# A change to a kernel

A Trainium2 kernel in raw Bass. Each change is traced through the code before it is run; then its result is given, and at the end why.

## The inputs

From the reference program:

~~~python
kernel_name = 'mk_xattn_seq_d1_seqx_r4_4a12cb'
~~~

The reference program's inputs, by name, type and shape:

~~~text
x: float32 [4, 512, 320]
ctx_2048: float32 [4, 512, 512]
fside_Bx4x4_0: float32 [4, 4, 4]
L0_xattn_w_q: float32 [320, 320]
L0_xattn_w_k: float32 [512, 320]
L0_xattn_w_v: float32 [512, 320]
L0_xattn_w_k_ip: float32 [512, 320]
L0_xattn_w_v_ip: float32 [512, 320]
L0_xattn_w_out: float32 [320, 320]
L0_xattn_b_out: float32 [320]
~~~

## The kernel

This version passes the check below. Parts that the changes do not touch are left out, as marked.

~~~python
import concourse.bass as bass
from concourse import mybir
from contextlib import ExitStack
def cross_attention_kernel(
    nc: bass.Bass,
    x: bass.AP,
    x_t: bass.AP,
    ctx_t: bass.AP,
    ctx_ip_t: bass.AP,
    bbox: bass.AP,
    w_q: bass.AP,
    w_k: bass.AP,
    w_v: bass.AP,
    w_k_ip: bass.AP,
    w_v_ip: bass.AP,
    w_out: bass.AP,
    b_out: bass.AP,
    grid: bass.AP,
    eye: bass.AP,
    out: bass.AP,
):
    fp32 = mybir.dt.float32
    bf16 = mybir.dt.bfloat16
    ALU = mybir.AluOpType
    ACT = mybir.ActivationFunctionType
    AX = mybir.AxisListType
    B, S, D = x.shape
    C = ctx_t.shape[1]
    H, DH, NIP = 20, D // 20, 8
    T = ctx_t.shape[2] - NIP
    NEG = -10000.0
    GH = 4
    NG = H // GH
    NT = 4
    QT, KT = S // NT, T // NT
    HT = 128 // DH
    NC = C // 128
    TILES = [(t, min(128, D - 128 * t)) for t in range((D + 127) // 128)]
    ND = len(TILES)
    PAIRS = [(0, 0), (1, 0), (2, 0), (0, 1), (1, 1), (0, 2), (1, 2)]
    SR = DH * len(PAIRS)
    STEPS, SLOTS = NG * NT, GH
    UNITS = STEPS * SLOTS
    LEAD = 6
    SCALE = float(DH) ** -0.5
    PLAN = {
        (0, 1): ("pt", 0), (0, 3): ("q", 0), (1, 1): ("pt", 1), (1, 3): ("k", 0),
        (2, 1): ("mt", 1), (2, 2): ("oip", 0), (2, 3): ("ips", 1), (3, 0): ("oip", 1), (3, 2): ("q", 1),
        (4, 1): ("oip", 2), (4, 3): ("k", 1), (5, 2): ("f", 0), (6, 1): ("mt", 2), (6, 2): ("f", 1),
        (6, 3): ("ips", 2), (7, 1): ("qk", 2), (8, 2): ("f", 2), (9, 1): ("v", 0), (10, 1): ("mt", 3),
        (10, 3): ("ips", 3), (11, 1): ("v", 1), (13, 1): ("v", 2), (14, 1): ("mt", 4),
        (14, 3): ("ips", 4), (15, 1): ("v", 3), (18, 1): ("mt", 0), (18, 3): ("ips", 0),
        (19, 3): ("f", 3),
    }
    FIRST = {(0, 1): ("kip", 0), (3, 3): ("vip", 0), (4, 1): ("ips_first", 0)}
    NEXT = ("q", "k", "qk", "v")
    LAST = ("pt", "oip", "f")
    PROLOGUE = ([("q", 0), ("k", 0), ("q", 1), ("k", 1), ("qk", 2)] + [("v", i) for i in range(NT)]
                + [("mt", 0)])
    EPILOGUE = ([("pt", 0), ("pt", 1)] + [("oip", i) for i in range(ND)]
                + [("f", i) for i in range(NT)])
    PROJ = [("q", 0), ("k", 0), ("q", 1), ("k", 1), ("qk", 2)]
    NP = len(PROJ)
    PROJ_OF = [(0, 1), (2, 3), (4,)]
    def plan(has_last, has_next):
        def kept(task):
            if task[0] in NEXT or task in (("mt", 0), ("ips", 0)):
                return has_next
            return has_last or task[0] not in LAST
        kept_tasks = {at: task for at, task in PLAN.items() if kept(task)}
        if not has_last:
            kept_tasks.update(FIRST)
            kept_tasks[5, 2] = kept_tasks.pop((2, 3))
        return kept_tasks
    def batch_of(task, b):
        if task[0] in NEXT or task in (("mt", 0), ("ips", 0)):
            return b + 1
        return b - 1 if task[0] in LAST else b
    class Turns:
        def __init__(self, tasks, half, odd):
            self.place = {task: n for n, task in enumerate(tasks)}
            self.half, self.odd, self.count = half, odd, len(tasks)
        def has(self, task):
            return task in self.place
        def bank(self, task):
            return (self.place[task] + self.odd) % 2
        def uses(self, task):
            return self.half + (self.place[task] + self.odd) // 2
        def done(self, task):
            return self.half * 2 + self.odd + self.place[task] + 1
    N0 = len(PROLOGUE)
    N1 = len(plan(False, True))
    NB = len(PLAN)
    assert NB % 2 == 0
    def turns(b, has_last, has_next):
        tasks = [plan(has_last, has_next)[at] for at in sorted(plan(has_last, has_next))]
        if not has_last:
            return Turns(tasks, N0 // 2, N0 % 2)
        return Turns(tasks, (N0 + N1) // 2 + (b - 1) * (NB // 2), (N0 + N1) % 2)
    PRO = Turns(PROLOGUE, 0, 0)
    before_end = N0 + N1 + (B - 2) * NB + len(plan(True, False))
    EPI = Turns(EPILOGUE, before_end // 2, before_end % 2)
    ctx = ExitStack()
    with ctx:
        def sb(name, shape, dt=fp32):
            return ctx.enter_context(nc.sbuf_tensor(name, shape, dt))
        def pb(name):
            return ctx.enter_context(nc.psum_tensor(name, [128, 512], fp32))
        def sem(name):
            return ctx.enter_context(nc.semaphore(name))
# ... lines 111 to 121 left out
        qst = sb("qst", [128, H, S], bf16)
        kst = sb("kst", [128, H, T], bf16)
# ... lines 124 to 129 left out
        P = sb("P", [KT, 2, GH, S])
        og = sb("og", [128, 2, S])
        num = sb("num", [128, ND, S])
        den = sb("den", [128, ND, S])
        oT = sb("oT", [128, ND, S])
        xres = sb("xres", [128, NT, D])
        ob = sb("ob", [128, NT, D])
        cipT = sb("cipT", [128, NC, B * NIP])
        kipr = sb("kipr", [128, ND, B * NIP])
        kipp = sb("kipp", [128, 3, ND, B * NIP], bf16)
        kipst = sb("kipst", [SR, H, B * NIP], bf16)
# ... lines 141 to 143 left out
        ips = sb("ips", [128, NT, H * NIP])
# ... lines 145 to 151 left out
        anyin = sb("anyin", [128, B * NT])
        mask = sb("mask", [128, B, NT, NIP])
        parts_d = nc.dram_tensor("parts_scratch", [NP, 3, 128, S], bf16, kind="Internal").ap()
        kip_d = nc.dram_tensor("kip_scratch", [3, ND, 128, B * NIP], bf16, kind="Internal").ap()
        vip_d = nc.dram_tensor("vip_scratch", [B * NIP, D], fp32, kind="Internal").ap()
        og_d = nc.dram_tensor("og_scratch", [NG, GH, 2, DH, S], fp32, kind="Internal").ap()
        st_bank = [pb(f"st_bank{i}") for i in range(2)]
        mx_bank = [pb(f"mx_bank{i}") for i in range(2)]
        pv_bank = [pb(f"pv_bank{i}") for i in range(2)]
# ... lines 161 to 165 left out
        zeroed_v, zeroed_p, idb_made = sem("zeroed_v"), sem("zeroed_p"), sem("idb_made")
        work_done = sem("work_done")
        work_free = [sem(f"work_free{i}") for i in range(2)]
# ... lines 169 to 177 left out
        st_done, exp_done, pv_done = sem("st_done"), sem("exp_done"), sem("pv_done")
        og_made, og_out = sem("og_made"), sem("og_out")
        placed = [sem(f"placed{t}") for t in range(ND)]
        den_inv, normed = sem("den_inv"), sem("normed")
        kip_first, kip_step, kip_parts, kip_out, kip_in = (sem("kip_first"), sem("kip_step"),
                                                           sem("kip_parts"), sem("kip_out"), sem("kip_in"))
        vip_out, vblocks_in, vb_made = sem("vip_out"), sem("vblocks_in"), sem("vb_made")
# ... lines 185 to 192 left out
        def _(sp):
            def load_x(b):
                for t, rows in TILES:
                    sp.dma_start(xT[0:rows, t, :], x_t[b, 128 * t:128 * t + rows]).then_inc(x_in, 16)
            def load_ctx(b):
                sp.dma_start(cT[:, :, :], ctx_t[b].rearrange("(c p) n -> p c n", p=128)).then_inc(c_in, 16)
            def store_parts(i, b):
                sp.wait_ge(parts_made, NP * b + i + 1)
                if not (isinstance(b, int) and b == 0):
                    sp.wait_ge(stacked[i // 2], 16 * 2 * len(PAIRS) * b)
                sp.dma_start(parts_d[i].rearrange("i r s -> r i s"), parts[:, i]).then_inc(parts_out[i], 16)
            def fill_stacks(t, b, units_done):
                for i in PROJ_OF[t]:
                    sp.wait_ge(parts_out[i], 16 * (b + 1))
                if units_done is None:
                    sp.wait_ge(zeroed_v, 6)
                else:
                    sp.wait_ge(st_done, units_done)
                rows = TILES[t][1]
                for kind, stack, width in ((0, qst, S), (1, kst, T)):
                    tile, r = (2 * t + kind, 0) if rows == 128 else (NP - 1, kind * rows)
                    for slot, pair in enumerate(PAIRS):
                        sp.dma_start(
                            stack[slot * DH:(slot + 1) * DH, t * HT:t * HT + rows // DH, :],
                            parts_d[tile, pair[kind], r:r + rows, 0:width].rearrange("(h d) s -> d h s", d=DH),
                        ).then_inc(stacked[t], 16)
            def put_maxima(n, g, tn):
                sp.wait_ge(work_free[tn.bank(("mt", g))], tn.uses(("mt", g)) + 1)
                for i in range(3):
                    sp.dma_start(qst[SR + i:SR + i + 1, g * GH:(g + 1) * GH, :].rearrange("o h s -> o (h s)"),
                                 mT[i * GH * NT:(i + 1) * GH * NT, :]).then_inc(m_rows, 16)
            def place_output(b, g, tn=None):
                n = NG * b + g
                sp.wait_ge(og_made, n + 1)
                if g == 0 and tn.has(("oip", 2)):
                    sp.wait_ge(work_free[tn.bank(("oip", 2))], tn.uses(("oip", 2)) + 1)
                sp.dma_start(og_d[g].rearrange("j c d s -> (j c d) s"), og[:, g % 2]).then_inc(og_out, 16)
                sp.wait_ge(og_out, 16 * (n + 1))
                t, r = g // 2, (g % 2) * GH * DH
                for c, dst in ((0, num), (1, den)):
                    for j in range(1):
                        sp.dma_start(dst[r:r + GH * DH, t, :], og_d[g, :, c]).then_inc(placed[t], 16)
            def load_residual(b):
                sp.dma_start(xres[:, :, :], x[b].rearrange("(n p) d -> p n d", p=QT)).then_inc(xres_in, 16)
            def store_output(b, i, tn):
                sp.wait_ge(work_free[tn.bank(("f", i))], tn.uses(("f", i)) + 1)
                sp.dma_start(out[b, i * QT:(i + 1) * QT], ob[:, i]).then_inc(stored, 16)
            def store_image_prompt(tn):
                sp.wait_ge(kip_parts, 1)
                for i in range(3):
                    for t, rows in TILES:
                        sp.dma_start(kip_d[i, t, 0:rows], kipp[0:rows, i, t]).then_inc(kip_out, 16)
                sp.wait_ge(kip_out, 16 * 3 * ND)
                for slot, pair in enumerate(PAIRS):
                    for t, rows in TILES:
                        sp.dma_start(kipst[slot * DH:(slot + 1) * DH, t * HT:t * HT + rows // DH, :],
                                     kip_d[pair[1], t, 0:rows].rearrange("(h d) m -> d h m", d=DH)).then_inc(kip_in, 16)
                sp.wait_ge(work_free[tn.bank(("vip", 0))], tn.uses(("vip", 0)) + 1)
                sp.dma_start(vip_d, vips[:, :]).then_inc(vip_out, 16)
            def lay_blocks():
                sp.wait_ge(vip_out, 16)
                sp.wait_ge(zeroed_p, 2)
                for h in range(H):
                    t, r = h // HT, h % (2 * HT) * NIP
                    sp.dma_start(vblocks[r:r + NIP, :, t, h % HT * DH:(h % HT + 1) * DH],
                                 vip_d.rearrange("(b k) c -> k b c", k=NIP)[:, :, h * DH:(h + 1) * DH]).then_inc(vblocks_in, 16)
            def iteration(b, has_last, has_next):
                tn = turns(b, has_last, has_next)
                for s in range(STEPS):
                    if s == 0 and has_last:
                        place_output(b - 1, NG - 1)
                    if s == 1 and has_last:
                        store_parts(4, b)
                        fill_stacks(2, b, UNITS * b)
                    if s == 1 and not has_last:
                        store_image_prompt(tn)
                    if s % 4 == 3 and (has_next or s < STEPS - 1):
                        put_maxima(0, (s + 1) // 4 % NG, tn)
                    if s == 4:
                        if not has_last:
                            lay_blocks()
                    if s == 4 and has_next:
                        store_parts(0, b + 1)
                        store_parts(1, b + 1)
                    if s == 10 and has_last:
                        for i in range(NT - 1):
                            store_output(b - 1, i, tn)
                    if s == 8 and has_next:
                        store_parts(2, b + 1)
                        store_parts(3, b + 1)
                        fill_stacks(0, b + 1, UNITS * b + 32)
                    if s == 8 and has_next and not (isinstance(b, int) and b == B - 2):
                        sp.wait_ge(work_done, tn.done(("qk", 2)))
                        load_x(b + 2)
                    if s % 4 == 2 and s > 4:
                        place_output(b, s // 4 - 1, tn)
                    if s == 16 and has_next:
                        fill_stacks(1, b + 1, UNITS * b + 64)
                        if not (isinstance(b, int) and b == B - 2):
                            sp.wait_ge(work_done, tn.done(("v", NT - 1)))
                            load_ctx(b + 2)
                if has_last:
                    store_output(b - 1, NT - 1, tn)
                load_residual(b)
            load_x(0)
            sp.dma_start(wq[:, 0:2, :], w_q[0:256].rearrange("(t p) d -> p t d", p=128)).then_inc(wq_in, 16)
            sp.dma_start(wq[0:TILES[-1][1], ND - 1, :], w_q[256:D]).then_inc(wq_in, 16)
            load_ctx(0)
            sp.dma_start(idf[:, :], eye).then_inc(eye_in, 16)
# ... lines 302 to 305 left out
            for i in range(2, NP):
                store_parts(i, 0)
            fill_stacks(1, 0, None)
            fill_stacks(2, 0, None)
            sp.wait_ge(work_done, PRO.done(("v", NT - 1)))
            put_maxima(0, 0, PRO)
            load_x(1)
            load_ctx(1)
            for t, rows in TILES:
                sp.dma_start(wo[0:rows, t, :], w_out[128 * t:128 * t + rows]).then_inc(wo_in, 16)
            sp.dma_start(bias[:, :], b_out.unsqueeze(0).broadcast_to([128, D])).then_inc(bias_in, 16)
            iteration(0, False, True)
            for b in range(1, B - 1):
                iteration(b, True, True)
            iteration(B - 1, True, False)
            place_output(B - 1, NG - 1)
            for i in range(NT):
                store_output(B - 1, i, EPI)
            sp.wait_ge(stored, 16 * NT * B)
            for t in range(ND):
                sp.wait_ge(stacked[t], 16 * 2 * len(PAIRS) * B)
        @block.tensor
        def _(pe):
            def taken(task, tn):
                pe.wait_ge(work_free[tn.bank(task)], tn.uses(task) + 1)
            def task(which, b, tn):
                kind, i = which
# ... lines 333 to 359 left out
                elif kind == "mt":
                    pe.wait_ge(m_parts, NG * b + i + 1)
                    last = nc.tensor.transpose(bank[:, :].bitcast(bf16)[0:3 * GH * NT, 0:128], mparts[:, :], idb[:, :])
                elif kind in ("ips", "ips_first"):
                    if kind == "ips_first":
                        pe.wait_ge(kip_in, 16 * ND * len(PAIRS))
                    for n in range(NT):
                        for j in range(GH):
                            h = i * GH + j
# ... lines 369 to 372 left out
                elif kind == "pt":
                    pe.wait_ge(ip_probs, b + 1)
                    cols = min(128, H * NIP - 128 * i)
                    for n in range(NT):
# ... lines 377 to 406 left out
            def st(b, s, j):
                g, kt = s // NT, s % NT
                h = g * GH + j
                i = UNITS * b + s * SLOTS + j
                if kt == 0 and j == 0:
                    pe.wait_ge(m_rows, 48 * (NG * b + g + 1))
                if not (isinstance(i, int) and i < 2):
                    pe.wait_ge(exp_done, i - 1)
                nc.tensor.matmul(st_bank[j % 2][0:KT, :], kst[:, h, kt * KT:(kt + 1) * KT], qst[:, h, :],
                                 start=True, stop=True).then_inc(st_done, 1)
            def mx(b, u, j):
                g, n = u // NT, u % NT
                h = g * GH + j
                i = UNITS * b + u * SLOTS + j
                if n == 0 and j == 0 and g % 2 == 0:
                    pe.wait_ge(stacked[g // 2], 16 * 2 * len(PAIRS) * (b + 1))
                if not (isinstance(i, int) and i < 2):
                    pe.wait_ge(mx_read, i - 1)
                nc.tensor.matmul(mx_bank[j % 2][:, 0:T], qst[0:SR, h, n * QT:(n + 1) * QT], kst[0:SR, h, :],
                                 start=True, stop=True).then_inc(mx_done, 1)
# ... lines 427 to 438 left out
            def iteration(b, has_last, has_next):
                tn = turns(b, has_last, has_next)
                tasks = plan(has_last, has_next)
                for s in range(STEPS):
                    for j in range(SLOTS):
                        st(b, s, j)
                        u = s + LEAD
                        if u < STEPS:
                            mx(b, u, j)
                        elif has_next:
                            mx(b + 1, u - STEPS, j)
                        if (s, j) in tasks:
                            which = tasks[s, j]
                            task(which, batch_of(which, b), tn)
                        if j == 1 and s > 0:
                            pv(b, s - 1)
                pv(b, STEPS - 1)
            pe.wait_ge(zeroed_v, 4)
            pe.wait_ge(wq_in, 32)
            for which in PROLOGUE:
                if which == ("k", 0):
                    pe.wait_ge(wk_in, 16)
                if which == ("v", 0):
                    pe.wait_ge(wv_in, 16)
                if which[0] == "v":
                    for j in range(SLOTS):
                        mx(0, which[1], j)
                if which == ("mt", 0):
                    pe.wait_ge(idb_made, 1)
                task(which, 0, PRO)
            pe.wait_ge(wo_in, 16 * ND)
            for u in range(NT, LEAD):
                for j in range(SLOTS):
# ... lines 472 to 480 left out
            def copy_out(dst, src, which, tn):
                nc.scalar.activation(dst, src, ACT.Copy).then_inc(work_free[tn.bank(which)], 1)
            def task(which, b, tn):
                kind, i = which
                if kind in ("oip", "f"):
                    return
                bank = work[tn.bank(which)]
                act.wait_ge(work_done, tn.done(which))
                if which in PROJ:
                    n = PROJ.index(which)
                    if not (isinstance(b, int) and b == 0):
                        act.wait_ge(parts_out[n], 16 * b)
                    nc.scalar.activation(parts[:, n, 0, :], bank[:, :], ACT.Copy).then_inc(first_part, 1)
                elif kind == "v":
                    if i == 0 and not (isinstance(b, int) and b == 0):
                        act.wait_ge(values_made, NG * b)
                    copy_out(vst[:, i, :], bank[0:KT, 0:D], which, tn)
                elif kind == "mt":
                    n = NG * b + i
                    if not (isinstance(n, int) and n == 0):
                        act.wait_ge(m_rows, 48 * n)
                    copy_out(mT[:, :], bank[:, :].bitcast(bf16)[0:3 * GH * NT, 0:128], which, tn)
                elif kind in ("ips", "ips_first"):
                    if not (isinstance(b, int) and b == 0):
                        act.wait_ge(ip_masked, b)
                    nc.scalar.activation(ips[:, :, i * GH * NIP:(i + 1) * GH * NIP],
                                         bank[:, 0:NT * GH * NIP].rearrange("p (n c) -> p n c", n=NT),
                                         ACT.Copy, scale=SCALE).then_inc(work_free[tn.bank(which)], 1)
                elif kind == "pt":
                    cols = min(128, H * NIP - 128 * i)
                    copy_out(pT[0:cols, i, :], bank[0:cols, :], which, tn)
                elif kind == "kip":
                    for t, rows in TILES:
                        nc.scalar.activation(kipp[0:rows, 0, t], bank[0:rows, t * B * NIP:(t + 1) * B * NIP],
                                             ACT.Copy).then_inc(kip_first, 1)
                elif kind == "vip":
                    copy_out(vips[:, :], bank[0:B * NIP, 0:D], which, tn)
            def exp(b, s, j):
                i = UNITS * b + s * SLOTS + j
                act.wait_ge(st_done, i + 1)
                step = STEPS * b + s
                if j == 0 and not (isinstance(step, int) and step < 2):
                    act.wait_ge(pv_done, step - 1)
                nc.scalar.activation(P[:, s % 2, j, :], st_bank[j % 2][0:KT, :], ACT.Exp,
                                     scale=SCALE).then_inc(exp_done, 1)
            def take_output(b, g):
                n = NG * b + g
                act.wait_ge(pv_done, NT * (n + 1))
                earlier = n - {0: 1, 1: 3}.get(g, 2)
                if not (isinstance(earlier, int) and earlier < 0):
                    act.wait_ge(og_out, 16 * (earlier + 1))
                nc.scalar.activation(og[:, g % 2, :], pv_bank[g % 2][:, :], ACT.Copy).then_inc(og_made, 1)
            def iteration(b, has_last, has_next):
                tn = turns(b, has_last, has_next)
                tasks = plan(has_last, has_next)
                for s in range(STEPS):
                    for j in range(SLOTS):
                        exp(b, s, j)
                        if (s, j) in tasks:
                            which = tasks[s, j]
                            task(which, batch_of(which, b), tn)
                        if j == 2 and s > 0 and s % NT == 0:
                            take_output(b, s // NT - 1)
                        if (s, j) == (1, 2) and not has_last:
                            act.wait_ge(work_done, tn.done(("kip", 0)))
                            act.dma_start(wip[:, :, :], w_v_ip.rearrange("(c p) d -> p c d", p=128)).then_inc(wip_in, 16)
                        if (s, j) == (17, 0):
                            act.wait_ge(ip_shifted, b + 1)
                            nc.scalar.activation(ipp[:, :, :], ipp[:, :, :], ACT.Exp).then_inc(ip_exp, 1)
                take_output(b, NG - 1)
# ... lines 551 to 565 left out
        def _(dve):
            def task(which, b, tn):
                kind, i = which
                if kind not in ("q", "k", "qk", "oip", "f", "kip"):
                    return
                bank = work[tn.bank(which)]
                free = work_free[tn.bank(which)]
                if which in PROJ:
                    p = PROJ.index(which)
                    n = NP * b + p
                    dve.wait_ge(first_part, n + 1)
                    if not (isinstance(n, int) and n < 2):
                        dve.wait_ge(parts_made, n if p == 0 else n - 1)
                    nc.vector.tensor_tensor(resid[:, p % 2, :], bank[:, :], parts[:, p, 0, :],
                                            ALU.subtract).then_inc(free, 1)
                    dve.wait_ge(free, tn.uses(which) + 1)
                    nc.vector.tensor_copy(parts[:, p, 1, :], resid[:, p % 2, :]).then_inc(second_part, 1)
                elif kind == "oip":
                    rows = TILES[i][1]
                    dve.wait_ge(work_done, tn.done(which))
                    dve.wait_ge(normed, ND * b + i + 1)
                    nc.vector.tensor_tensor(oT[0:rows, i, :], bank[0:rows, :], num[0:rows, i, :],
                                            ALU.add).then_inc(free, 1)
                elif kind == "f":
                    dve.wait_ge(work_done, tn.done(which))
                    if i == 0:
                        dve.wait_ge(res_made, b + 1)
                        if not (isinstance(b, int) and b == 0):
                            dve.wait_ge(stored, 16 * NT * b)
                    nc.vector.tensor_tensor(ob[:, i, :], bank[:, 0:D], xres[:, i, :], ALU.add).then_inc(free, 1)
                elif kind == "kip":
                    w = B * NIP
                    dve.wait_ge(kip_first, ND)
                    for t, rows in TILES:
                        nc.vector.tensor_tensor(kipr[0:rows, t], bank[0:rows, t * w:(t + 1) * w],
                                                kipp[0:rows, 0, t], ALU.subtract).then_inc(kip_step, 1)
                    dve.wait_ge(kip_step, ND)
                    for t, rows in TILES:
                        nc.vector.tensor_copy(kipp[0:rows, 1, t], kipr[0:rows, t]).then_inc(kip_step, 1)
                    dve.wait_ge(kip_step, 2 * ND)
                    for t, rows in TILES:
                        last = nc.vector.tensor_tensor(kipp[0:rows, 2, t], kipr[0:rows, t], kipp[0:rows, 1, t], ALU.subtract)
                        if t < ND - 1:
                            last.then_inc(kip_step, 1)
                    last.then_inc(kip_parts, 1)
                    dve.wait_ge(kip_parts, 1)
                    nc.vector.memset(kipr[0:1, 0, 0:1], 0.0).then_inc(free, 1)
            def row_max(b, u, j):
                n = u % NT
                i = UNITS * b + u * SLOTS + j
                dve.wait_ge(mx_done, i + 1)
                nc.vector.tensor_reduce(mrow[:, j * NT + n:j * NT + n + 1], mx_bank[j % 2][:, 0:T],
                                        axis=AX.X, op=ALU.max).then_inc(mx_read, 1)
            def cut_maxima(b, g):
                n = NG * b + g
                w = GH * NT
                dve.wait_ge(mx_read, UNITS * b + (g + 1) * NT * SLOTS)
                nc.vector.tensor_scalar(mparts[:, 0:w], mrow[:, :], -1.0, None, ALU.mult).then_inc(m_step, 1)
                dve.wait_ge(m_step, 3 * n + 1)
                nc.vector.scalar_tensor_tensor(out=mres[:, :], in0=mrow[:, :], scalar=-1.0, in1=mparts[:, 0:w],
                                               op0=ALU.mult, op1=ALU.subtract).then_inc(m_step, 1)
                dve.wait_ge(m_step, 3 * n + 2)
                nc.vector.tensor_copy(mparts[:, w:2 * w], mres[:, :]).then_inc(m_step, 1)
                dve.wait_ge(m_step, 3 * n + 3)
                nc.vector.tensor_tensor(mparts[:, 2 * w:3 * w], mres[:, :], mparts[:, w:2 * w],
                                        ALU.subtract).then_inc(m_parts, 1)
            def invert_den(b, t, n):
                rows = TILES[t][1]
                if n == 0:
                    dve.wait_ge(placed[t], (b + 1) * (64 if t < 2 else 32))
                part = den[0:rows, t, n * QT:(n + 1) * QT]
                nc.vector.reciprocal(part, part).then_inc(den_inv, 1)
            def iteration(b, has_last, has_next):
                tn = turns(b, has_last, has_next)
                tasks = plan(has_last, has_next)
                for s in range(STEPS):
                    for j in range(SLOTS):
                        u = s + LEAD
                        if u < STEPS:
                            row_max(b, u, j)
                        elif has_next:
                            row_max(b + 1, u - STEPS, j)
                        if j == SLOTS - 1 and s % NT == 1:
                            if u < STEPS:
                                cut_maxima(b, u // NT)
                            elif has_next:
                                cut_maxima(b + 1, u // NT - NG)
                        if (s, j) in tasks:
                            which = tasks[s, j]
                            task(which, batch_of(which, b), tn)
                        if j == 0 and s in (1, 2) and has_last:
                            invert_den(b - 1, 2, 2 * s - 2)
                            invert_den(b - 1, 2, 2 * s - 1)
                        if j == 2 and s in (11, 12):
                            invert_den(b, 0, 2 * s - 22)
                            invert_den(b, 0, 2 * s - 21)
                        if (s, j) == (16, 0):
                            dve.wait_ge(ip_masked, b + 1)
                            nc.vector.tensor_reduce(ipmax[:, :], ipp[:, :, :].rearrange("p n (h k) -> p (n h) k", k=NIP),
                                                    axis=AX.X, op=ALU.max).then_inc(ip_max, 1)
                        if s == 19:
                            invert_den(b, 1, j)
                        if (s, j) == (18, 0):
                            dve.wait_ge(ip_exp, b + 1)
                            nc.vector.tensor_reduce(ipden[:, :], ipp[:, :, :].rearrange("p n (h k) -> p (n h) k", k=NIP),
                                                    axis=AX.X, op=ALU.add).then_inc(ip_step, 1)
                            dve.wait_ge(ip_step, b + 1)
                            nc.vector.reciprocal(ipden[:, :], ipden[:, :]).then_inc(ip_inv, 1)
            for padded in (xT, wq, wo, oT):
                nc.vector.memset(padded[TILES[-1][1]:128, ND - 1, :], 0.0).then_inc(zeroed_v, 1)
            nc.vector.memset(qst[96:128, :, :].rearrange("p h s -> p (h s)"), 0.0).then_inc(zeroed_v, 1)
            nc.vector.memset(kst[96:128, :, :].rearrange("p h s -> p (h s)"), 1.0).then_inc(zeroed_v, 1)
            for which in PROLOGUE:
                if which[0] == "v":
                    for j in range(SLOTS):
                        row_max(0, which[1], j)
                if which == ("v", 0):
                    dve.wait_ge(eye_in, 16)
                    nc.vector.tensor_copy(idb[:, :], idf[:, :]).then_inc(idb_made, 1)
                if which == ("mt", 0):
                    cut_maxima(0, 0)
# ... lines 687 to 705 left out
            mask_rows = mask[:, :, :, :].rearrange("p b n k -> p (b n) k")
            nc.vector.tensor_scalar(mask_rows[:, :, 4:8], inside, 1.0, -NEG, ALU.subtract, ALU.mult).then_inc(mask_made, 1)
            dve.wait_ge(box_step, 4 * B + 4)
            nc.vector.tensor_scalar(mask_rows[:, :, 0:4], anyin[:, :].unsqueeze(2).broadcast_to([128, B * NT, 4]),
                                    NEG, None, ALU.mult).then_inc(mask_made, 1)
            iteration(0, False, True)
            for b in range(1, B - 1):
                iteration(b, True, True)
            iteration(B - 1, True, False)
            for n in range(NT):
                invert_den(B - 1, 2, n)
            for which in EPILOGUE:
                task(which, B - 1, EPI)
        @block.gpsimd
        def _(pool):
            def cut(p, b, tn):
                n = NP * b + p
                pool.wait_ge(second_part, n + 1)
                if not (isinstance(b, int) and b == 0):
                    pool.wait_ge(parts_out[p], 16 * b)
                nc.gpsimd.tensor_tensor(out=parts[:, p, 2, :], in0=resid[:, p % 2, :], in1=parts[:, p, 1, :],
                                        op=ALU.subtract).then_inc(parts_made, 1)
            def lay_values(b, g, tn):
                if g == 0:
                    for i in (NT - 2, NT - 1):
                        pool.wait_ge(work_free[tn.bank(("v", i))], tn.uses(("v", i)) + 1)
                if not (isinstance(b, int) and b == 0):
                    pool.wait_ge(pv_done, STEPS * (b - 1) + NT * (g + 1))
                nc.gpsimd.tensor_copy(
                    vaug[:, :, g * GH:(g + 1) * GH, 0:DH],
                    vst[:, :, g * GH * DH:(g + 1) * GH * DH].rearrange("p n (h d) -> p n h d", d=DH)).then_inc(values_made, 1)
            def normalise(b, t):
                rows = TILES[t][1]
                pool.wait_ge(den_inv, NT * (ND * b + t + 1))
                nc.gpsimd.tensor_tensor(out=num[0:rows, t], in0=num[0:rows, t], in1=den[0:rows, t],
                                        op=ALU.mult).then_inc(normed, 1)
            def add_bias(b):
                pool.wait_ge(xres_in, 16 * (b + 1))
                nc.gpsimd.tensor_tensor(out=xres[:, :, :], in0=xres[:, :, :],
                                        in1=bias[:, :].unsqueeze(1).broadcast_to([128, NT, D]),
                                        op=ALU.add).then_inc(res_made, 1)
            heads = ipp[:, :, :].rearrange("p n (h k) -> p (n h) k", k=NIP)
            def mask_scores(b, tn):
                pool.wait_ge(work_free[tn.bank(("ips", 4))], tn.uses(("ips", 4)) + 1)
                if tn.has(("pt", 1)):
                    pool.wait_ge(work_done, tn.done(("pt", 1)))
                for n in range(NT):
                    last = nc.gpsimd.tensor_tensor(
                        out=ipp[:, n].rearrange("p (h k) -> p h k", k=NIP),
                        in0=ips[:, n].rearrange("p (h k) -> p h k", k=NIP),
                        in1=mask[:, b, n, :].unsqueeze(1).broadcast_to([128, H, NIP]), op=ALU.add)
                last.then_inc(ip_masked, 1)
            def shift(b):
                pool.wait_ge(ip_max, b + 1)
                nc.gpsimd.tensor_tensor(out=heads, in0=heads, in1=ipmax[:, :].unsqueeze(2).broadcast_to([128, NT * H, NIP]),
                                        op=ALU.subtract).then_inc(ip_shifted, 1)
            def probabilities(b):
                pool.wait_ge(ip_inv, b + 1)
                nc.gpsimd.tensor_tensor(out=heads, in0=heads, in1=ipden[:, :].unsqueeze(2).broadcast_to([128, NT * H, NIP]),
                                        op=ALU.mult).then_inc(ip_probs, 1)
            def lay_ip_values(b, tn):
                if isinstance(b, int) and b == 0:
                    pool.wait_ge(vblocks_in, 16 * H)
                if tn.has(("oip", 2)):
                    pool.wait_ge(work_done, tn.done(("oip", 2)))
                nc.gpsimd.tensor_copy(vb[:, :, :], vblocks[:, b, :, :]).then_inc(vb_made, 1)
            def iteration(b, has_last, has_next):
                tn = turns(b, has_last, has_next)
                if has_last:
                    lay_values(b, NG - 1, None)
                    normalise(b - 1, 2)
                    add_bias(b - 1)
                if has_next:
                    for p in range(NP):
                        cut(p, b + 1, tn)
                normalise(b, 0)
                lay_ip_values(b, tn)
                mask_scores(b, tn)
                if has_next:
                    for g in range(3):
                        lay_values(b + 1, g, tn)
                shift(b)
                if has_next:
                    lay_values(b + 1, 3, tn)
                probabilities(b)
                normalise(b, 1)
            nc.gpsimd.memset(vblocks[:, :, :, :].rearrange("p b t c -> p (b t c)"), 0.0).then_inc(zeroed_p, 1)
            nc.gpsimd.memset(pT[:, 1, :], 0.0).then_inc(zeroed_p, 1)
            pool.wait_ge(zeroed_p, 2)
            nc.gpsimd.memset(vaug[:, :, :, :].rearrange("p n h c -> p (n h c)"), 1.0).then_inc(zeroed_p, 1)
            pool.wait_ge(zeroed_p, 3)
            for p in range(NP):
                cut(p, 0, PRO)
            for g in range(NG):
                lay_values(0, g, PRO)
            pool.wait_ge(bias_in, 16)
            pool.wait_ge(mask_made, 2)
            iteration(0, False, True)
            for b in range(1, B - 1):
# ... lines 805 to 808 left out
_INS = ['fside_Bx4x4_0', 'L0_xattn_w_q', 'L0_xattn_w_k', 'L0_xattn_w_v',
        'L0_xattn_w_k_ip', 'L0_xattn_w_v_ip', 'L0_xattn_w_out', 'L0_xattn_b_out']
def kernel(**inputs):
# ... lines 812 to 817 left out
    def give(name, a):
        arrays[name] = a
        args.append(nc.dram_tensor(name, a.shape, _mybir.dt.from_np(a.dtype), kind="ExternalInput").ap())
# ... lines 821 to 830 left out
    def line(n):
        c = _np.arange(n, dtype=_np.float32) * (_np.float32(1) / _np.float32(n - 1))
        c[-1] = 1
        return c
# ... lines 835 to 839 left out
    args.append(nc.dram_tensor("out_0_dram", shape, _mybir.dt.float32, kind="ExternalOutput").ap())
# ... lines 841 to 844 left out
~~~

## The check

Each version is built for the chip and then run in the instruction-level simulator with its race detector on. The run must end, and the outputs must be finite and agree with the reference within bounds. A version can fail by a data race, a semaphore race, a deadlock, NaN or inf, wrong values, a read of memory that it has not written, or a refusal by the build. The simulator fills memory that was never written with NaN and refuses most reads of bytes that still belong to an earlier tile.

## Change 1, to the kernel above

~~~diff
--- before.py
+++ after.py
@@ -44,15 +44,15 @@
     LEAD = 6
     SCALE = float(DH) ** -0.5
     PLAN = {
-        (0, 1): ("pt", 0), (0, 3): ("q", 0), (1, 1): ("pt", 1), (1, 3): ("k", 0),
-        (2, 1): ("mt", 1), (2, 2): ("oip", 0), (2, 3): ("ips", 1), (3, 0): ("oip", 1), (3, 2): ("q", 1),
-        (4, 1): ("oip", 2), (4, 3): ("k", 1), (5, 2): ("f", 0), (6, 1): ("mt", 2), (6, 2): ("f", 1),
-        (6, 3): ("ips", 2), (7, 1): ("qk", 2), (8, 2): ("f", 2), (9, 1): ("v", 0), (10, 1): ("mt", 3),
-        (10, 3): ("ips", 3), (11, 1): ("v", 1), (13, 1): ("v", 2), (14, 1): ("mt", 4),
-        (14, 3): ("ips", 4), (15, 1): ("v", 3), (18, 1): ("mt", 0), (18, 3): ("ips", 0),
-        (19, 3): ("f", 3),
+        (0, 3): ("q", 0), (1, 1): ("pt", 0), (1, 3): ("k", 0), (2, 1): ("mt", 1), (2, 3): ("ips", 1),
+        (3, 1): ("q", 1), (4, 1): ("pt", 1), (4, 3): ("k", 1), (5, 1): ("oip", 0), (6, 1): ("mt", 2),
+        (6, 3): ("ips", 2), (7, 1): ("qk", 2), (7, 3): ("oip", 1), (8, 2): ("oip", 2),
+        (9, 1): ("v", 0), (10, 1): ("mt", 3), (10, 2): ("f", 0), (10, 3): ("ips", 3),
+        (11, 1): ("v", 1), (12, 2): ("f", 1), (13, 1): ("v", 2), (14, 1): ("mt", 4),
+        (14, 3): ("ips", 4), (15, 1): ("v", 3), (16, 1): ("f", 2), (18, 1): ("mt", 0),
+        (18, 3): ("ips", 0), (19, 3): ("f", 3),
     }
-    FIRST = {(0, 1): ("kip", 0), (3, 3): ("vip", 0), (4, 1): ("ips_first", 0)}
+    FIRST = {(0, 1): ("kip", 0), (3, 3): ("vip", 0), (5, 1): ("ips_first", 0)}
     NEXT = ("q", "k", "qk", "v")
     LAST = ("pt", "oip", "f")
     PROLOGUE = ([("q", 0), ("k", 0), ("q", 1), ("k", 1), ("qk", 2)] + [("v", i) for i in range(NT)]
@@ -70,7 +70,7 @@
         kept_tasks = {at: task for at, task in PLAN.items() if kept(task)}
         if not has_last:
             kept_tasks.update(FIRST)
-            kept_tasks[5, 2] = kept_tasks.pop((2, 3))
+            kept_tasks[5, 3] = kept_tasks.pop((2, 3))
         return kept_tasks
     def batch_of(task, b):
         if task[0] in NEXT or task in (("mt", 0), ("ips", 0)):
@@ -131,6 +131,7 @@
         og = sb("og", [128, 2, S])
         num = sb("num", [128, ND, S])
         den = sb("den", [128, ND, S])
+        denc = sb("denc", [128, 2, GH * S // 128])
         oT = sb("oT", [128, ND, S])
         xres = sb("xres", [128, NT, D])
         ob = sb("ob", [128, NT, D])
@@ -152,8 +153,9 @@
         anyin = sb("anyin", [128, B * NT])
         mask = sb("mask", [128, B, NT, NIP])
         parts_d = nc.dram_tensor("parts_scratch", [NP, 3, 128, S], bf16, kind="Internal").ap()
-        kip_d = nc.dram_tensor("kip_scratch", [3, ND, 128, B * NIP], bf16, kind="Internal").ap()
+        kip_d = nc.dram_tensor("kip_scratch", [3, D, B * NIP], bf16, kind="Internal").ap()
         vip_d = nc.dram_tensor("vip_scratch", [B * NIP, D], fp32, kind="Internal").ap()
+        den_d = nc.dram_tensor("den_scratch", [NG, GH, S], fp32, kind="Internal").ap()
         og_d = nc.dram_tensor("og_scratch", [NG, GH, 2, DH, S], fp32, kind="Internal").ap()
         st_bank = [pb(f"st_bank{i}") for i in range(2)]
         mx_bank = [pb(f"mx_bank{i}") for i in range(2)]
@@ -178,7 +180,7 @@
         st_done, exp_done, pv_done = sem("st_done"), sem("exp_done"), sem("pv_done")
         og_made, og_out = sem("og_made"), sem("og_out")
         placed = [sem(f"placed{t}") for t in range(ND)]
-        den_inv, normed = sem("den_inv"), sem("normed")
+        den_in, den_inv, den_out, normed = sem("den_in"), sem("den_inv"), sem("den_out"), sem("normed")
         kip_first, kip_step, kip_parts, kip_out, kip_in = (sem("kip_first"), sem("kip_step"),
                                                            sem("kip_parts"), sem("kip_out"), sem("kip_in"))
         vip_out, vblocks_in, vb_made = sem("vip_out"), sem("vblocks_in"), sem("vb_made")
@@ -205,7 +207,7 @@
                 for i in PROJ_OF[t]:
                     sp.wait_ge(parts_out[i], 16 * (b + 1))
                 if units_done is None:
-                    sp.wait_ge(zeroed_v, 6)
+                    sp.wait_ge(zeroed_p, 2)
                 else:
                     sp.wait_ge(st_done, units_done)
                 rows = TILES[t][1]
@@ -224,14 +226,22 @@
             def place_output(b, g, tn=None):
                 n = NG * b + g
                 sp.wait_ge(og_made, n + 1)
-                if g == 0 and tn.has(("oip", 2)):
-                    sp.wait_ge(work_free[tn.bank(("oip", 2))], tn.uses(("oip", 2)) + 1)
+                read = ("oip", g // 2)
+                if g % 2 == 0 and tn is not None and tn.has(read):
+                    sp.wait_ge(work_free[tn.bank(read)], tn.uses(read) + 1)
                 sp.dma_start(og_d[g].rearrange("j c d s -> (j c d) s"), og[:, g % 2]).then_inc(og_out, 16)
                 sp.wait_ge(og_out, 16 * (n + 1))
                 t, r = g // 2, (g % 2) * GH * DH
-                for c, dst in ((0, num), (1, den)):
-                    for j in range(1):
-                        sp.dma_start(dst[r:r + GH * DH, t, :], og_d[g, :, c]).then_inc(placed[t], 16)
+                sp.dma_start(denc[:, g % 2, :], og_d[g, :, 1, 0].rearrange("j (r w) -> j r w", r=128 // GH)).then_inc(den_in, 16)
+                sp.dma_start(num[r:r + GH * DH, t, :], og_d[g, :, 0]).then_inc(placed[t], 16)
+            def spread_den(b, g):
+                n = NG * b + g
+                t, r = g // 2, (g % 2) * GH * DH
+                sp.wait_ge(den_inv, n + 1)
+                sp.dma_start(den_d[g].rearrange("j (r w) -> j r w", r=128 // GH), denc[:, g % 2, :]).then_inc(den_out, 16)
+                sp.wait_ge(den_out, 16 * (n + 1))
+                sp.dma_start(den[r:r + GH * DH, t, :],
+                             den_d[g].unsqueeze(1).broadcast_to([GH, DH, S])).then_inc(placed[t], 16)
             def load_residual(b):
                 sp.dma_start(xres[:, :, :], x[b].rearrange("(n p) d -> p n d", p=QT)).then_inc(xres_in, 16)
             def store_output(b, i, tn):
@@ -239,19 +249,18 @@
                 sp.dma_start(out[b, i * QT:(i + 1) * QT], ob[:, i]).then_inc(stored, 16)
             def store_image_prompt(tn):
                 sp.wait_ge(kip_parts, 1)
-                for i in range(3):
-                    for t, rows in TILES:
-                        sp.dma_start(kip_d[i, t, 0:rows], kipp[0:rows, i, t]).then_inc(kip_out, 16)
-                sp.wait_ge(kip_out, 16 * 3 * ND)
+                for t, rows in TILES:
+                    sp.dma_start(kip_d[:, 128 * t:128 * t + rows].rearrange("i r m -> r i m"),
+                                 kipp[0:rows, :, t]).then_inc(kip_out, 16)
+                sp.wait_ge(kip_out, 16 * ND)
                 for slot, pair in enumerate(PAIRS):
-                    for t, rows in TILES:
-                        sp.dma_start(kipst[slot * DH:(slot + 1) * DH, t * HT:t * HT + rows // DH, :],
-                                     kip_d[pair[1], t, 0:rows].rearrange("(h d) m -> d h m", d=DH)).then_inc(kip_in, 16)
+                    sp.dma_start(kipst[slot * DH:(slot + 1) * DH, :, :],
+                                 kip_d[pair[1]].rearrange("(h d) m -> d h m", d=DH)).then_inc(kip_in, 16)
                 sp.wait_ge(work_free[tn.bank(("vip", 0))], tn.uses(("vip", 0)) + 1)
                 sp.dma_start(vip_d, vips[:, :]).then_inc(vip_out, 16)
             def lay_blocks():
                 sp.wait_ge(vip_out, 16)
-                sp.wait_ge(zeroed_p, 2)
+                sp.wait_ge(zeroed_p, 3)
                 for h in range(H):
                     t, r = h // HT, h % (2 * HT) * NIP
                     sp.dma_start(vblocks[r:r + NIP, :, t, h % HT * DH:(h % HT + 1) * DH],
@@ -262,8 +271,11 @@
                     if s == 0 and has_last:
                         place_output(b - 1, NG - 1)
                     if s == 1 and has_last:
-                        store_parts(4, b)
                         fill_stacks(2, b, UNITS * b)
+                    if s == 2 and has_last:
+                        spread_den(b - 1, NG - 1)
+                    if s > 4 and s % 4 == 0:
+                        spread_den(b, s // 4 - 2)
                     if s == 1 and not has_last:
                         store_image_prompt(tn)
                     if s % 4 == 3 and (has_next or s < STEPS - 1):
@@ -274,13 +286,13 @@
                     if s == 4 and has_next:
                         store_parts(0, b + 1)
                         store_parts(1, b + 1)
-                    if s == 10 and has_last:
+                    if s == 17 and has_last:
                         for i in range(NT - 1):
                             store_output(b - 1, i, tn)
                     if s == 8 and has_next:
-                        store_parts(2, b + 1)
-                        store_parts(3, b + 1)
                         fill_stacks(0, b + 1, UNITS * b + 32)
+                        for i in range(2, NP):
+                            store_parts(i, b + 1)
                     if s == 8 and has_next and not (isinstance(b, int) and b == B - 2):
                         sp.wait_ge(work_done, tn.done(("qk", 2)))
                         load_x(b + 2)
@@ -291,6 +303,8 @@
                         if not (isinstance(b, int) and b == B - 2):
                             sp.wait_ge(work_done, tn.done(("v", NT - 1)))
                             load_ctx(b + 2)
+                    if s == STEPS - 1:
+                        spread_den(b, NG - 2)
                 if has_last:
                     store_output(b - 1, NT - 1, tn)
                 load_residual(b)
@@ -306,9 +320,9 @@
             for i in range(2, NP):
                 store_parts(i, 0)
             fill_stacks(1, 0, None)
+            put_maxima(0, 0, PRO)
             fill_stacks(2, 0, None)
             sp.wait_ge(work_done, PRO.done(("v", NT - 1)))
-            put_maxima(0, 0, PRO)
             load_x(1)
             load_ctx(1)
             for t, rows in TILES:
@@ -319,6 +333,7 @@
                 iteration(b, True, True)
             iteration(B - 1, True, False)
             place_output(B - 1, NG - 1)
+            spread_den(B - 1, NG - 1)
             for i in range(NT):
                 store_output(B - 1, i, EPI)
             sp.wait_ge(stored, 16 * NT * B)
@@ -362,7 +377,7 @@
                     last = nc.tensor.transpose(bank[:, :].bitcast(bf16)[0:3 * GH * NT, 0:128], mparts[:, :], idb[:, :])
                 elif kind in ("ips", "ips_first"):
                     if kind == "ips_first":
-                        pe.wait_ge(kip_in, 16 * ND * len(PAIRS))
+                        pe.wait_ge(kip_in, 16 * len(PAIRS))
                     for n in range(NT):
                         for j in range(GH):
                             h = i * GH + j
@@ -460,9 +475,10 @@
                     pe.wait_ge(wk_in, 16)
                 if which == ("v", 0):
                     pe.wait_ge(wv_in, 16)
-                if which[0] == "v":
-                    for j in range(SLOTS):
-                        mx(0, which[1], j)
+                if which[0] == "v" and which[1] >= 2:
+                    for u in (2 * which[1] - 4, 2 * which[1] - 3):
+                        for j in range(SLOTS):
+                            mx(0, u, j)
                 if which == ("mt", 0):
                     pe.wait_ge(idb_made, 1)
                 task(which, 0, PRO)
@@ -629,12 +645,9 @@
                 dve.wait_ge(m_step, 3 * n + 3)
                 nc.vector.tensor_tensor(mparts[:, 2 * w:3 * w], mres[:, :], mparts[:, w:2 * w],
                                         ALU.subtract).then_inc(m_parts, 1)
-            def invert_den(b, t, n):
-                rows = TILES[t][1]
-                if n == 0:
-                    dve.wait_ge(placed[t], (b + 1) * (64 if t < 2 else 32))
-                part = den[0:rows, t, n * QT:(n + 1) * QT]
-                nc.vector.reciprocal(part, part).then_inc(den_inv, 1)
+            def invert_den(b, g):
+                dve.wait_ge(den_in, 16 * (NG * b + g + 1))
+                nc.vector.reciprocal(denc[:, g % 2, :], denc[:, g % 2, :]).then_inc(den_inv, 1)
             def iteration(b, has_last, has_next):
                 tn = turns(b, has_last, has_next)
                 tasks = plan(has_last, has_next)
@@ -653,18 +666,14 @@
                         if (s, j) in tasks:
                             which = tasks[s, j]
                             task(which, batch_of(which, b), tn)
-                        if j == 0 and s in (1, 2) and has_last:
-                            invert_den(b - 1, 2, 2 * s - 2)
-                            invert_den(b - 1, 2, 2 * s - 1)
-                        if j == 2 and s in (11, 12):
-                            invert_den(b, 0, 2 * s - 22)
-                            invert_den(b, 0, 2 * s - 21)
+                        if (s, j) == (2, 2) and has_last:
+                            invert_den(b - 1, NG - 1)
+                        if s > 4 and (s % NT, j) == (3, 2):
+                            invert_den(b, s // NT - 1)
                         if (s, j) == (16, 0):
                             dve.wait_ge(ip_masked, b + 1)
                             nc.vector.tensor_reduce(ipmax[:, :], ipp[:, :, :].rearrange("p n (h k) -> p (n h) k", k=NIP),
                                                     axis=AX.X, op=ALU.max).then_inc(ip_max, 1)
-                        if s == 19:
-                            invert_den(b, 1, j)
                         if (s, j) == (18, 0):
                             dve.wait_ge(ip_exp, b + 1)
                             nc.vector.tensor_reduce(ipden[:, :], ipp[:, :, :].rearrange("p n (h k) -> p (n h) k", k=NIP),
@@ -673,12 +682,11 @@
                             nc.vector.reciprocal(ipden[:, :], ipden[:, :]).then_inc(ip_inv, 1)
             for padded in (xT, wq, wo, oT):
                 nc.vector.memset(padded[TILES[-1][1]:128, ND - 1, :], 0.0).then_inc(zeroed_v, 1)
-            nc.vector.memset(qst[96:128, :, :].rearrange("p h s -> p (h s)"), 0.0).then_inc(zeroed_v, 1)
-            nc.vector.memset(kst[96:128, :, :].rearrange("p h s -> p (h s)"), 1.0).then_inc(zeroed_v, 1)
             for which in PROLOGUE:
-                if which[0] == "v":
-                    for j in range(SLOTS):
-                        row_max(0, which[1], j)
+                if which[0] == "v" and which[1] >= 2:
+                    for u in (2 * which[1] - 4, 2 * which[1] - 3):
+                        for j in range(SLOTS):
+                            row_max(0, u, j)
                 if which == ("v", 0):
                     dve.wait_ge(eye_in, 16)
                     nc.vector.tensor_copy(idb[:, :], idf[:, :]).then_inc(idb_made, 1)
@@ -712,8 +720,7 @@
             for b in range(1, B - 1):
                 iteration(b, True, True)
             iteration(B - 1, True, False)
-            for n in range(NT):
-                invert_den(B - 1, 2, n)
+            invert_den(B - 1, NG - 1)
             for which in EPILOGUE:
                 task(which, B - 1, EPI)
         @block.gpsimd
@@ -736,7 +743,7 @@
                     vst[:, :, g * GH * DH:(g + 1) * GH * DH].rearrange("p n (h d) -> p n h d", d=DH)).then_inc(values_made, 1)
             def normalise(b, t):
                 rows = TILES[t][1]
-                pool.wait_ge(den_inv, NT * (ND * b + t + 1))
+                pool.wait_ge(placed[t], (b + 1) * (64 if t < 2 else 32))
                 nc.gpsimd.tensor_tensor(out=num[0:rows, t], in0=num[0:rows, t], in1=den[0:rows, t],
                                         op=ALU.mult).then_inc(normed, 1)
             def add_bias(b):
@@ -789,11 +796,16 @@
                     lay_values(b + 1, 3, tn)
                 probabilities(b)
                 normalise(b, 1)
+            pair_of_ones = 1.0 + 0x3F80 / 2.0 ** 23
+            nc.gpsimd.memset(qst[96:128, :, :].rearrange("p h s -> p (h s)").bitcast(fp32), 0.0).then_inc(zeroed_p, 1)
+            nc.gpsimd.memset(kst[96:128, :, :].rearrange("p h s -> p (h s)").bitcast(fp32), pair_of_ones).then_inc(zeroed_p, 1)
+            pool.wait_ge(zeroed_p, 2)
             nc.gpsimd.memset(vblocks[:, :, :, :].rearrange("p b t c -> p (b t c)"), 0.0).then_inc(zeroed_p, 1)
+            pool.wait_ge(zeroed_p, 3)
             nc.gpsimd.memset(pT[:, 1, :], 0.0).then_inc(zeroed_p, 1)
-            pool.wait_ge(zeroed_p, 2)
+            pool.wait_ge(zeroed_p, 4)
             nc.gpsimd.memset(vaug[:, :, :, :].rearrange("p n h c -> p (n h c)"), 1.0).then_inc(zeroed_p, 1)
-            pool.wait_ge(zeroed_p, 3)
+            pool.wait_ge(zeroed_p, 5)
             for p in range(NP):
                 cut(p, 0, PRO)
             for g in range(NG):
~~~

### Trace

1. The diff, hunk by hunk.
- PLAN/FIRST: tasks get new (s, j) places; `ips_first` moves to (5,1) and first-trip `ips 1` to (5,3). Touches the two work banks, `work_done`, `work_free`.
- New `denc` [128, 2, 16]; `den_d` scratch; `kip_d` becomes [3, D, B*NIP]; new semaphores `den_in`, `den_out`.
- `fill_stacks` waits `zeroed_p` 2 instead of `zeroed_v` 6.
- `place_output`/`spread_den`: the denominator goes og_d, denc, reciprocal, den_d, den.
- `store_image_prompt`: fewer, larger DMAs; `kip_in` total is 16*7.
- `lay_blocks` waits `zeroed_p` 3.
- SP iteration: `store_parts(4)` one batch earlier, outputs stored at s=17, spreads at 8, 12, 16, 19 and the next s=2.
- Prologue: `put_maxima` before `fill_stacks(2)`; mx and row_max u=0..3 inside v2, v3.
- DVE `invert_den` per group; Pool `normalise` waits `placed`; the qst/kst memsets move to Pool as fp32.

2. Task count. The new PLAN holds 5 projections, 5 mt, 5 ips, 4 v, 2 pt, 3 oip and 4 f, which is 28, so `assert NB % 2 == 0` holds. The first trip drops 9 and adds 3, giving 22. FIRST's (5,1) lands where `oip 0` was dropped, and (0,1), (3,3), (5,3) are vacant. No task is overwritten, and all engines build `turns` from the same sorted keys.

3. Fill pattern. Is `1.0 + 0x3F80 / 2.0 ** 23` two bf16 ones? The fp32 word is 0x3F800000 plus mantissa 0x3F80, which is 0x3F803F80. Each half is 0x3F80, bf16 1.0. H*S and H*T are even because H=20. Partition start 96 and SBUF operands suit GpSimd.

4. `zeroed_p`. Order: qst 1, kst 2, wait 2, vblocks 3, wait 3, pT 4, wait 4, vaug 5, wait 5. Can value 2 be met by anything other than both stack memsets? No: `pool.wait_ge(zeroed_p, 2)` precedes vblocks. `lay_blocks` waiting 3 covers vblocks. It no longer covers pT; does another edge? Pool passes `wait_ge(zeroed_p, 5)` before its first `cut`, and the later pT users follow `ip_probs` and `vb_made` from Pool. That closes pT.

5. Does `st` read rows 112..127 before the memsets? `st` waits `m_rows`, which SP raises after `fill_stacks(1, 0, None)` and its `zeroed_p` wait. Rows 112..114 of qst are written by `put_maxima` after that same wait. `zeroed_v` now ends at 4 and `pe.wait_ge(zeroed_v, 4)` still meets it. SP lines 302 to 305 are left out; no verdict is taken from them.

6. Prologue circularity. `put_maxima(0,0,PRO)` needs mt 0, which needs m_parts, which needs 16 `mx_read`. The units u=0..3 are group 0 and, of the stacks, wait only `stacked[0]`; u=4,5 are group 1 and take no stack wait because `g % 2 == 0` fails. Group 4 needs `stacked[2]` first at s=10 (u=16). So `fill_stacks(2)` after `put_maxima` is not needed by it. PE and DVE both issue u=0,1 at v2 and u=2,3 at v3, in one order.

7. Denominator shapes. DH=16 follows from `D // 20` with D=320; seven pairs plus three maxima rows then fit in 128, and the tiles are 128, 128, 64 (`w_q[256:D]`). `og_d[g,:,1,0]` is [4,512], seen as [4,32,16], 2048 elements; `denc[:, g%2, :]` is [128,16], also 2048. Every d of c=1 carries the same sum of ones, so d=0 suffices. The store restores j, r, w order, and the broadcast [4,16,512] fills den's 64 rows in (j, d) order. The num copy pairs [64,512] with [4,16,512] by the same element count.

8. `den_in` and `den_inv`. SP places g=0..3 at s=6,10,14,18 and g=4 at the next s=0; it spreads g=0 at 8, 1 at 12, 2 at 16, 3 at 19, 4 at the next s=2. DVE inverts at s=7,11,15,19 (j=2) and the next (2,2). Group n's spread waits `den_inv` n+1, which follows `den_in` 16(n+1), before n+1 is placed. Thus only one `den_in` DMA is in flight.

9. denc reuse. Slot 0 serves g=0, 2, 4, then the next batch's 0. Could place(b,0) at s=6 overwrite slot 0 while g=4's store reads it? `sp.wait_ge(den_out, 16 * (n + 1))` at s=2 says that store finished. The den broadcast issues only after the same wait, so it reads landed den_d bytes, which the Trainium skill's DMA page requires of dependent DMAs.

10. Reuse of num, den, og_d and den_d across batches. The old code waited `oip 2` at g=0. Now g=0 waits `oip 0` at (5,1) and g=2 waits `oip 1` at (7,3). Each oip on DVE waited `normed`, behind Pool's read of den and num and behind `placed`. Group 4 is called with tn None: is it unguarded? It writes tile 2 at s=0 of trip b, and the old reader is `oip 2` at (8,2) of trip b-1. SP at s=17 of trip b-1 waits the `work_free` of f 0..2, later on DVE and after further counts of the same bank pair, whose use is serialised by PE's `work_free` waits. Same-bank counts after `oip 2` therefore include it. The middle trip closes, and trip 0 has no earlier batch.

11. `placed` totals: tiles 0 and 1 get four DMAs, 64; tile 2 gets two, 32. `normalise` waits exactly that times b+1. The next batch's tile DMAs start only after oip, so no later increment can fill the count.

12. Circular waits in a middle trip. Pool starts with normalise(b-1,2), needing SP s=2, which needs DVE (2,2), which needs SP s=0. DVE before (2,2) has q0 and k0, whose `parts_made` needs are the prior batch's cuts. q1 at (3,1) needs cut 0, after s=2. SP s=8 needs DVE (7,2) and cut 4; qk at (7,1) feeds cut 4. Pool normalise(b,0) needs SP s=12, before DVE waits `ip_masked` at (16,0). SP s=17 needs f2 at (16,1). SP s=19 needs DVE (19,2), which needs s=18's place. Pool normalise(b,1) is last. No cycle.

13. `store_parts(4, b+1)` at s=8 waits `stacked[2]` 224(b+1); `fill_stacks(2, b)` ran at s=1, or in the prologue for b=0. `fill_stacks(2, b+1)` at the next s=1 finds `parts_out[4]` at 16(b+2). Final `stacked` totals remain 224*B.

14. Image prompt. Stores move [rows,3,m] against [rows,3,m], three DMAs, and `kip_out` 48 is their full total. Seven loads are [16,20,m] each; `ips_first` waits 112. Every kip_d row below D is written.

15. Outputs. f0 waits all earlier `stored`; the last store of the previous batch is at trip end, before. `load_residual` follows the f3 wait. In the tail, place, invert and spread of group 4 match on SP and DVE, before EPI.

16. PE `oip` and `f` bodies are left out (partly left out: kernel, task); their waits on pT and oT cannot be read and are not guessed at. The riskiest new access is group 4's unguarded write of num tile 2, closed by the s=17 `work_free` waits in `store_output`. No printed line yields a fault, so the forecast is a pass.

Verdict before the run: it passes the check (chance of passing: 83 in 100).

### Result

The version passed the check.

## Why change 1 passed

A near version deadlocked:

~~~text
DeadlockException: Deadlock detected!
simulate(): machine quiescent with 9 timeline(s) still parked — deadlock:
  Core 0: SP waits for ACT, ACT waits for PE, PE waits for SP.
  Core 0: SP is stuck at I-318 (DMACopy, kernel.py:231): work_free1 (Sem117) is 22 and must be >= 23. ACT I-3618 (Activation, kernel.py:497) would add 1, but comes 18 instructions after I-3588, where ACT is stuck; 34 more instructions would add to it.
  Core 0: ACT is stuck at I-3588 (EventSemaphore, just before kernel.py:539): st_done (Sem135) is 112 and must be >= 113. PE I-1659 (Matmult, kernel.py:429) would add 1, but comes 1 instruction after I-1658, where PE is stuck; 207 more instructions would add to it.
[cut]
~~~

From that version to this one:

~~~diff
--- before.py
+++ after.py
@@ -227,6 +227,7 @@
                 n = NG * b + g
                 sp.wait_ge(og_made, n + 1)
-                if g == 0 and tn.has(("oip", 2)):
-                    sp.wait_ge(work_free[tn.bank(("oip", 2))], tn.uses(("oip", 2)) + 1)
+                read = ("oip", g // 2)
+                if g % 2 == 0 and tn is not None and tn.has(read):
+                    sp.wait_ge(work_free[tn.bank(read)], tn.uses(read) + 1)
                 sp.dma_start(og_d[g].rearrange("j c d s -> (j c d) s"), og[:, g % 2]).then_inc(og_out, 16)
                 sp.wait_ge(og_out, 16 * (n + 1))
~~~

The place that could most easily break is the wait before a group overwrites `num`. Deciding rule, from the code: SP's program order may not put a wait before the DMA that its releasing task needs.

The near version kept `if g == 0 and tn.has(("oip", 2))`, while the changed PLAN puts `oip 2` at (8,2). SP meets that wait at s=6. At s=7 it would issue `put_maxima` for group 2, and PE needs those `m_rows` at (8,0). PE then never reaches (8,2).

The message fits: 113 = 80 + 32 + 1, the exp of trip 1, s=8, j=0. In that trip `oip 2` is task 13 on bank 1, with `uses` 22, so its wait is 23, the value printed. PE's park fits the `m_rows` wait: the message says that PE waits for SP, and it puts the park at the instruction before the `st` matmul. The ACT increment it names is merely a later one on that semaphore.

The passing version sets `read = ("oip", g // 2)`: g=0 at s=6 waits for `oip 0` at (5,1), and g=2 at s=14 for `oip 1` at (7,3), both earlier. `tn is not None` covers group 4. In the original kernel `oip 2` stood at (4,1), before s=6, so the same wait closed.

On a chip. No chip run of this version is shown, and a pass in the simulator leaves that open.

The trace in hindsight. The forecast was right. Step 10 comes nearest to deciding it: it pairs g=0 with `oip 0` at (5,1) and g=2 with `oip 1` at (7,3), and step 8 gives s=6 and s=14. Step 12 searches for cycles but leaves out these two waits, so the nearest deadlock was never tested against `put_maxima`. It is also false in "Pool starts with normalise(b-1,2)": `lay_values(b, NG - 1, None)` comes first in a middle trip, but it waits only for `pv_done` counts of the trip before, so it adds no cycle.

Step 16 is false in "riskiest new access is group 4's unguarded write": `place_output(b - 1, NG - 1)` already wrote `num`; what changed is its guard, formerly the g=0 wait on `oip 2`, now the s=17 waits. `f 1`, task 19, shares bank 1 with `oip 2`, task 13, so step 10's closure holds.

Steps 5 and 16 name left-out lines; the pass settles those doubts for the simulator only.

To carry over. When tasks move in a fixed schedule, recheck each cross-engine wait on a moved task: the waiting engine must not still owe, later in its own order, a DMA that the task's engine needs first.
